# A change to a kernel

A Trainium2 kernel in raw Bass. Each change is traced through the code before it is run; then its result is given, and at the end why.

## The inputs

From the reference program:

~~~python
kernel_name = 'mk_flamingo_gated_d2_seqx_r8_74b1d4'
~~~

The reference program's inputs, by name, type and shape:

~~~text
x: float32 [4, 256, 256]
itok_BxS_13_99985: int32 [4, 256]
ctx_2048: float32 [4, 256, 256]
g_xattn: float32 [2]
g_ffn: float32 [2]
L0_ffn_w_gate: float32 [1024, 256]
L0_ffn_w_up: float32 [1024, 256]
L0_ffn_w_down: float32 [256, 1024]
L1_xattn_Wq: float32 [256, 2048]
L1_xattn_Wk: float32 [256, 2048]
L1_xattn_Wv: float32 [256, 2048]
L1_xattn_Wo: float32 [2048, 256]
L1_ffn_gate_w: float32 [32, 256]
L1_ffn_gate_bias: float32 [32]
L1_ffn_fc1_w: float32 [128, 256]
L1_ffn_fc2_w: float32 [256, 128]
L1_ffn_w1: float32 [32, 128, 128]
L1_ffn_w2: float32 [32, 128, 128]
L1_ffn_shared_up_w: float32 [512, 256]
L1_ffn_shared_down_w: float32 [256, 512]
~~~

## The kernel

This version passes the check below. Parts that the changes do not touch are left out, as marked.

~~~python
import concourse.bass as bass
from concourse import mybir
from contextlib import ExitStack
def flamingo_two_layer_kernel(nc, x, ids, ctx_t, g_xattn, g_ffn, w_gate_t, w_up_t, w_down_t,
                              w_qk, w_v, w_o, gate_w_t, gate_bias, fc1_t, fc2_t, w1_t, w2_t,
                              shared_up_t, shared_down_t, consts, cw_scratch, out, batches):
    F32, F32R, BF16, I32 = mybir.dt.float32, mybir.dt.float32r, mybir.dt.bfloat16, mybir.dt.int32
    ALU, ACT, AX = mybir.AluOpType, mybir.ActivationFunctionType, mybir.AxisListType
    P = 128
    T, D = x.shape
    NB = batches
    S = T // NB
    NT = T // P
    DC = D // P
    NG = 2
    GN = NT // NG
    GT = T // NG
    INTER = w_gate_t.shape[1]
    IC = INTER // P
    NH = w_qk.shape[0]
    E = gate_w_t.shape[1]
    NGRP, TOPG, TOPK = 4, 2, 8
    EG = E // NGRP
    SI = shared_up_t.shape[1]
    SC = SI // P
    LN_EPS, Q_EPS = 1e-5, 1e-5
    ROUTED_SCALE = 2.5
    TOK_PER_EXPERT = 12500 // NB
    ROUND = 12582912.0
    RSQRT_GUESS = float(0x5F3759DF - 2**31)
    QK_SCALE = float(P) ** -0.5
    W_COUNT = float(INTER * D)
    ctx = ExitStack()
    with ctx:
        def sb(name, shape, dt=F32, where=None):
            return (where or ctx).enter_context(nc.sbuf_tensor(name, shape, dt))
        def sem(name):
            return ctx.enter_context(nc.semaphore(name))
# ... lines 39 to 142 left out
        before = sb("before", [P, NGRP, NGRP], F32, region)
# ... lines 144 to 166 left out
        ps = ctx.enter_context(nc.psum_tensor("ps", [P, 8, 512], F32))
# ... lines 168 to 186 left out
        y0_filled, y0_taken = sem("y0_filled"), sem("y0_taken")
        wsum_done, wtot_filled, wscale_done, w_ternary = (
            sem("wsum_done"), sem("wtot_filled"), sem("wscale_done"), sem("w_ternary"))
        q1_ready, q1T_filled, q1T_done = sem("q1_ready"), sem("q1T_filled"), sem("q1T_done")
        had_copied = sem("had_copied")
        gate_filled, up0_filled, silu_done, inner_done = sem("gate_filled"), sem("up0_filled"), sem("silu_done"), sem("inner_done")
        fly_step, fly_done = sem("fly_step"), sem("fly_done")
        scales_ready = sem("scales_ready")
        fT_filled, fT_hi_done, fT_done = sem("fT_filled"), sem("fT_hi_done"), sem("fT_done")
        had_filled, s2_ready, q2_done, q2_clipped = sem("had_filled"), sem("s2_ready"), sem("q2_done"), sem("q2_clipped")
        q2T_filled, q2T_done, y1_filled, y1_taken = sem("q2T_filled"), sem("q2T_done"), sem("y1_filled"), sem("y1_taken")
        small_split = sem("small_split")
        qk_split, wv_split, wo_split = sem("qk_split"), sem("wv_split"), sem("wo_split")
        unit_filled, hi_done, lo_done = sem("unit_filled"), sem("hi_done"), sem("lo_done")
        max_done, exp_done, rsum_done, probs_done = sem("max_done"), sem("exp_done"), sem("rsum_done"), sem("probs_done")
        y2_filled, y2_taken = sem("y2_filled"), sem("y2_taken")
        su_hi_done, su_split = sem("su_hi_done"), sem("su_split")
        logit_filled, sc_done = sem("logit_filled"), sem("sc_done")
        xl_filled, xl_hi_done, xl_done = sem("xl_filled"), sem("xl_hi_done"), sem("xl_done")
        su_filled, su_relu, su_taken = sem("su_filled"), sem("su_relu"), sem("su_taken")
        y3_filled, y3_taken = sem("y3_filled"), sem("y3_taken")
        cw_ready, cwT_filled, cwT_done = sem("cw_ready"), sem("cwT_filled"), sem("cwT_done")
        w1_split = sem("w1_split")
        up_filled, relu_done, wa_done, e_z_done, down_done = (
            sem("up_filled"), sem("relu_done"), sem("wa_done"), sem("e_z_done"), sem("down_done"))
        yl_done, y4_filled, y4_taken = sem("yl_done"), sem("y4_filled"), sem("y4_taken")
        block = ctx.enter_context(nc.Block())
        STEP = ["S0", "S1", "Y0", "S2", "K0", "S3", "K1", "T0", "Y1", "T1", "V0", "T2",
                "Q0", "Q1", "T3", "O0", "V1", "O1"]
        RING = [u for u in STEP if u[0] != "Y"]
        BANK = {u: p % 4 for p, u in enumerate(RING)}
        RING0 = ["K0", "K1", "S0", "S1", "V0", "V1", "Z0", "T0", "T1", "S2", "S3", "Q0", "T2", "Q1", "T3", "O0", "O1"]
        BANK0 = {u: p % 4 for p, u in enumerate(RING0)}
        FIRST = ["K0", "K1", "V0", "V1", "V2", "V3", "Q0"]
        BEFORE_1 = len(FIRST) + len(RING0) - len(RING)
        LOOPED = NH // 4 * 4 - 4
        SPLITS = sum(u[0] != "S" for u in RING)
        def ring_of(i):
            if i == 0:
                return RING0
            if i == NH - 1:
                return [u for u in RING if u[0] not in "QKV"]
            return [u for u in RING if u[0] != "V"] if i == NH - 2 else RING
        def splits_of(i):
            return [u for u in ring_of(i) if u[0] != "S"]
        def filled(i, u, at=None):
            if at == NH - 1:
                return BEFORE_1 + len(RING) * (NH - 2) + len(ring_of(NH - 2)) + ring_of(at).index(u) + 1
            return i * len(RING) + ((BEFORE_1 if at != 0 else len(FIRST)) + ring_of(at).index(u) + 1)
        def split(i, u, at=None):
            if at == NH - 1:
                return BEFORE_1 + SPLITS * (NH - 2) + len(splits_of(NH - 2)) + splits_of(at).index(u) + 1
            return i * SPLITS + ((BEFORE_1 if at != 0 else len(FIRST)) + splits_of(at).index(u) + 1)
        def place(u, j):
            if u == "Z0":
                return "Q1", 0
            if u[0] == "V":
                return "V" + str(2 * (j % 2) + int(u[1])), 1 - j // 2
            return u, 1 - j % 2 if u[0] in "QK" else j % 2
        def split_before(i, u, at=None):
            if at == NH - 1:
                return split(NH - 2, u, NH - 2)
            if at == 1:
                return split(0, u, 0)
            return i * SPLITS + (split(0, u) - SPLITS)
        STAGES = [("G", 0), ("U", 0), ("C", 3), ("H", 2), ("F", 1), ("D", 3)]
        AFTER = {0: [("A", 0)], 1: [("A", 1)], 2: [("A", 2)], NT: [("N", 0)], NT + 1: [("A", 3), ("X", 0)],
                 NT + 2: [("X", 1), ("N", 1)]}
        STARTS = [["K0"], ["K1"], ["S0", "S1", "V0", "V1"]]
        REST = RING0[sum(len(us) for us in STARTS):]
        FFN = [("Q", 0)]
        for i in range(NT + 2):
            if i == GN - 1:
                FFN.append(("Q", 1))
            FFN += [(u, i - behind) for u, behind in STAGES if 0 <= i - behind < NT]
            FFN += AFTER.get(i, [])
        FFN += [("C", NT - 1), ("X", 1), ("D", NT - 1), ("X", 2), ("N", 1)]
        PAIRS = [4, 2, 6, 0]
        pair_of, user_before = {}, {}
        on_pair = [u for u in FFN if u[0] not in "DX"]
        for k, u in enumerate(on_pair):
            pair_of[u] = PAIRS[k % 4]
            user_before[u] = on_pair[k - 4] if k >= 4 else None
        XL_BANK = [3, 0]
        Y3_BANK = [0, 1, 3, 0]
        Y0_PAIR = [6, 0, 2, 6, 0, 2, 6, 0]
        pair_of["N", 1], user_before["N", 1] = pair_of["H", NT - 1], ("H", NT - 1)
        FIRST_OF = [(0, 1), (2, 3), (4, 5), (6,)]
        first_bank = {m: pair_of["A", n] + m % 2 for n, ms in enumerate(FIRST_OF) for m in ms}
        @block.sync
        def _(sp):
            sp.dma_start(xr[:, 0:GN, :], x[0:GT, :].rearrange("(n p) d -> p n d", p=P)).then_inc(ld_x[0], 16)
            sp.dma_start(cst[:, :, :], consts).then_inc(ld_const, 16)
            sp.dma_start(cT_raw[:, :, :], ctx_t.rearrange("(c p) n -> p c n", p=P)).then_inc(ld_ctx, 16)
            sp.dma_start(xr[:, GN:NT, :], x[GT:T, :].rearrange("(n p) d -> p n d", p=P)).then_inc(ld_x[1], 16)
            sp.dma_start(ids_row[:, :], ids.rearrange("(a t) -> a t", a=1).broadcast_to([P, T])).then_inc(ld_ids, 16)
            sp.dma_start(ids_col[:, :], ids.rearrange("(n p) -> p n", p=P),
                         allow_slow_non_contiguous=True).then_inc(ld_ids, 16)
            sp.dma_start(gl[:, 0:2], g_xattn.rearrange("(a t) -> a t", a=1).broadcast_to([P, 2])).then_inc(ld_gates, 16)
            sp.dma_start(gl[:, 2:4], g_ffn.rearrange("(a t) -> a t", a=1).broadcast_to([P, 2])).then_inc(ld_gates, 16)
            for i, (w, c) in enumerate(((w_gate_t, DC), (w_up_t, DC), (w_down_t, IC))):
                sp.dma_start(wraw[i][:, :].rearrange("p (c n) -> p c n", c=c),
                             w.rearrange("(c p) n -> p c n", p=P)).then_inc(ld_w[i], 16)
            for i in range(2):
                sp.dma_start(wqk_raw[i][:, :, :, :], w_qk[i]).then_inc(ld_qk[i], 16)
                sp.dma_start(wv_raw[i][:, :, :], w_v[i]).then_inc(ld_wv[i], 16)
                sp.dma_start(wo_raw[i][:, :], w_o[i]).then_inc(ld_wo[i], 16)
            sp.dma_start(fc1_raw[:, :, :], fc1_t.rearrange("(c p) n -> p c n", p=P)).then_inc(ld_small, 16)
            sp.dma_start(gw_raw[:, :, :], gate_w_t.rearrange("(c p) n -> p c n", p=P)).then_inc(ld_small, 16)
            sp.dma_start(fc2[:, :], fc2_t).then_inc(ld_small, 16)
            sp.dma_start(gbias[:, :], gate_bias.rearrange("(a t) -> a t", a=1).broadcast_to([P, E])).then_inc(ld_small, 16)
            def reload(i, j, pair):
                b = j % 2
                sp.wait_ge(qk_split, i + 1)
                sp.dma_start(wqk_raw[b][:, :, :, :], w_qk[i + 2]).then_inc(ld_qk[b], 16)
                if pair is not None:
                    sp.wait_ge(wv_split, pair + 1)
                    sp.dma_start(wv_raw[j // 2][:, :, :], w_v[pair + 2]).then_inc(ld_wv[j // 2], 16)
                sp.wait_ge(wo_split, i + 1)
                sp.dma_start(wo_raw[b][:, :], w_o[i + 2]).then_inc(ld_wo[b], 16)
            with sp.Fori(0, LOOPED // 4) as i:
                for j in range(4):
                    reload(i * 4 + j, j, None if j % 2 else i * 2 + j // 2)
            for j in range(2):
                reload(LOOPED + j, j, None)
            sp.wait_ge(y2_filled, 4)
            sp.dma_start(su_raw[:, :, :], shared_up_t.rearrange("(c p) n -> p c n", p=P)).then_inc(ld_shared, 16)
            sp.dma_start(sd[:, :, :], shared_down_t.rearrange("(c p) n -> p c n", p=P)).then_inc(ld_shared, 16)
            for i in range(2):
                sp.dma_start(w1_raw[i][:, :, :], w1_t[2 * i:2 * i + 2].rearrange("e p n -> p e n")).then_inc(ld_w1[i], 16)
                sp.dma_start(w2[i][:, :, :], w2_t[2 * i:2 * i + 2].rearrange("e p n -> p e n")).then_inc(ld_w2[i], 16)
            sp.wait_ge(cwT_done, 1)
            for n in range(NT):
                sp.dma_start(cw_scratch[:, n * P:(n + 1) * P],
                             cwT[(n % GN) * E:(n % GN + 1) * E, (n // GN) * P:(n // GN + 1) * P]).then_inc(cw_stored, 16)
            sp.wait_ge(cw_stored, 16 * NT)
            for j in range(4):
                sp.dma_start(cw_row[j][:, :], cw_scratch[j:j + 1, :].broadcast_to([P, T])).then_inc(ld_cw[j], 16)
            with sp.Fori(0, E // 4 - 1) as i:
                for b in range(2):
                    sp.wait_ge(w1_split, i * 2 + b + 1)
                    sp.dma_start(w1_raw[b][:, :, :], w1_t[bass.ds(i * 4 + (2 * b + 4), 2)].rearrange("e p n -> p e n")).then_inc(ld_w1[b], 16)
                    for j in (2 * b, 2 * b + 1):
                        sp.wait_ge(wa_done, i * 4 + j + 1)
                        sp.dma_start(cw_row[j][:, :], cw_scratch[bass.ds(i * 4 + (j + 4), 1), :].broadcast_to([P, T])).then_inc(ld_cw[j], 16)
                    sp.wait_ge(down_done, i * 4 + 2 * b + 2)
                    sp.dma_start(w2[b][:, :, :], w2_t[bass.ds(i * 4 + (2 * b + 4), 2)].rearrange("e p n -> p e n")).then_inc(ld_w2[b], 16)
            for g in range(NG):
                sp.wait_ge(y4_taken, GN * (g + 1))
                sp.dma_start(out[g * GT:(g + 1) * GT, :].rearrange("(n p) d -> p n d", p=P),
                             xr[:, g * GN:(g + 1) * GN, :]).then_inc(out_stored, 16)
            sp.wait_ge(out_stored, 16 * NG)
# ... lines 339 to 341 left out
            def own(ins):
                steps[0] += 1
                ins.then_inc(pool_step, 1)
                pool.wait_ge(pool_step, steps[0])
            nc.gpsimd.memset(ones[:, :], 1.0).then_inc(set_up, 1)
            nc.gpsimd.memset(zeros[:, :].bitcast(F32), 0.0).then_inc(set_up, 1)
            def high(dst, src):
                return nc.gpsimd.tensor_tensor(dst, src, zeros[:, 0:1].bitcast(F32).to_broadcast([P, src.shape[1]]), ALU.add)
# ... lines 350 to 353 left out
            def first_weights():
                for b in range(2):
                    pool.wait_ge(ld_qk[b], 16)
                    own(nc.gpsimd.tensor_copy(wqk_hi[b][:, :, :, :], wqk_raw[b][:, :, :, :]))
                    nc.gpsimd.tensor_tensor(wqk_lo[b][:, :, :, :], wqk_raw[b][:, :, :, :],
                                            wqk_hi[b][:, :, :, :].bitcast(F32), ALU.subtract).then_inc(qk_split, 1)
                pool.wait_ge(ld_wv[0], 16)
                own(nc.gpsimd.tensor_copy(wv_hi[:, :, :], wv_raw[0][:, :, :]))
                nc.gpsimd.tensor_tensor(wv_lo[:, :, :], wv_raw[0][:, :, :], wv_hi[:, :, :].bitcast(F32), ALU.subtract).then_inc(wv_split, 1)
# ... lines 363 to 387 left out
            def attend(i):
                for b in range(NB):
                    pool.wait_ge(rsum_done, i * NB + b + 1)
                    nc.gpsimd.tensor_tensor(probs[:, b, :, :], probs[:, b, :, :],
                                            rsum[:, b, :].unsqueeze(2).to_broadcast([P, 2, S]), ALU.mult).then_inc(probs_done, 1)
            def split_weights(par, load, qk, count):
                if qk:
                    pool.wait_ge(ld_qk[par], load + 32)
                    high(wqk_hi[par][:, :, :, :].rearrange("p w c n -> p (w c n)"), wqk_raw[par][:, :, :, :].rearrange("p w c n -> p (w c n)")).then_inc(pool_step, 1)
                pool.wait_ge(ld_wo[par], load + 16)
                high(wo_hi[par][:, :], wo_raw[par][:, :]).then_inc(pool_step, 1)
                pool.wait_ge(pool_step, count)
                if qk:
                    nc.gpsimd.tensor_tensor(wqk_lo[par][:, :, :, :], wqk_raw[par][:, :, :, :],
                                            wqk_hi[par][:, :, :, :].bitcast(F32), ALU.subtract).then_inc(qk_split, 1)
                nc.gpsimd.tensor_tensor(wo_lo[par][:, :], wo_raw[par][:, :], wo_hi[par][:, :].bitcast(F32),
                                        ALU.subtract).then_inc(wo_split, 1)
            def split_values(b, load, read, count):
                pool.wait_ge(ld_wv[b], load)
                pool.wait_ge(unit_filled, read)
                high(wv_hi[:, :, :].rearrange("p c n -> p (c n)"), wv_raw[b][:, :, :].rearrange("p c n -> p (c n)")).then_inc(pool_step, 1)
                pool.wait_ge(pool_step, count)
                nc.gpsimd.tensor_tensor(wv_lo[:, :, :], wv_raw[b][:, :, :], wv_hi[:, :, :].bitcast(F32), ALU.subtract).then_inc(wv_split, 1)
# ... lines 411 to 433 left out
            def split_w1(b, landed, count):
                pool.wait_ge(ld_w1[b], landed)
                high(w1_hi[b][:, :, :].rearrange("p e n -> p (e n)"), w1_raw[b][:, :, :].rearrange("p e n -> p (e n)")).then_inc(pool_step, 1)
                pool.wait_ge(pool_step, count)
                nc.gpsimd.tensor_tensor(w1_lo[b][:, :, :], w1_raw[b][:, :, :], w1_hi[b][:, :, :].bitcast(F32),
                                        ALU.subtract).then_inc(w1_split, 1)
# ... lines 440 to 447 left out
        def _(act):
            def norm_hi(k, g, bank):
                act.wait_ge(hT_filled, k * NG + g + 1)
                nc.scalar.activation(hT_hi[:, :, g * GT:(g + 1) * GT], ps[:, bank:bank + 2, :], ACT.Copy).then_inc(hT_hi_done, 1)
            act.wait_ge(ld_ctx, 16)
            nc.scalar.activation(cT_hi[:, :, :], cT_raw[:, :, :], ACT.Copy).then_inc(ctx_hi_done, 1)
            norm_hi(0, 0, 0)
            def sum_weight(i):
                act.wait_ge(ld_w[i], 16)
                return nc.scalar.activation(wq8[i][:, :], wraw[i][:, :], ACT.Abs, accum_out=wsum[:, i:i + 1])
            def first_expert(g):
                act.wait_ge(a_filled, NB * g + 1)
                nc.scalar.activation(a_sel[:, g, :, :], ps[:, 2:4, :], ACT.Copy).then_inc(a_first_copied, 1)
# ... lines 461 to 477 left out
            def tokens_back(g):
                act.wait_ge(q1T_filled, g + 1)
                b = pair_of["Q", g]
                nc.scalar.activation(qT[:, g, :, :], ps[:, b:b + 2, :], ACT.Copy, bias=-ROUND).then_inc(q1T_done, 1)
            def unit_dst(kind, half, par):
                if kind == "Q":
                    return qT_hi[par][:, half * GT:(half + 1) * GT], QK_SCALE
                if kind == "K":
                    return kT_hi[par][:, half * GT:(half + 1) * GT], 1.0
                if kind == "V":
                    return v_hi[par][:, 2 * half:2 * half + 2, :, :].rearrange("p n a d -> p (n a d)"), 1.0
                if kind == "T":
                    return pT_hi[:, half, :, :], 1.0
                return oT_hi[:, half * GT:(half + 1) * GT], 1.0
            def high_part(u, bank, par, at):
                act.wait_ge(unit_filled, at)
                dst, scale = unit_dst(u[0], int(u[1]), par)
                nc.scalar.activation(dst, ps[:, bank, :], ACT.Copy, scale=scale).then_inc(hi_done, 1)
            def attend(i, j, at=None, units=None):
                bank = BANK if at != 0 else BANK0
                for u in units or ring_of(at):
                    if u[0] == "S":
                        b = int(u[1])
                        act.wait_ge(max_done, i * NB + b + 1)
                        for t in range(2):
                            last = nc.scalar.activation(probs[:, b, t, :], ps[:, bank[u], t * S:(t + 1) * S], ACT.Exp,
                                                        bias=nmax[:, b, t:t + 1], accum_out=esum[:, b, t:t + 1])
                        last.then_inc(exp_done, 1)
                    else:
                        name, slot = place(u, j)
                        high_part(name, bank[u], slot, filled(i, u, at))
            tokens_back(0)
            for i in range(NT + 3):
                if i < NT:
                    act.wait_ge(gate_filled, i + 1)
                    b = pair_of["G", i]
                    nc.scalar.activation(inner[:, i % 2, :], ps[:, b:b + 2, :], ACT.Silu, scale=c_gate[:, i:i + 1])\
                        .then_inc(silu_done, 1)
                if i == GN - 1:
                    tokens_back(1)
                if 0 <= i - 3 < NT:
                    act.wait_ge(q2T_filled, i - 2)
                    b = pair_of["C", i - 3]
                    nc.scalar.activation(q2T[:, :, :], ps[:, b:b + 2, :], ACT.Copy, bias=-ROUND).then_inc(q2T_done, 1)
                if 0 <= i - 1 < NT:
                    act.wait_ge(fT_filled, i)
                    b = pair_of["F", i - 1]
                    nc.scalar.activation(fT_hi[:, :, :], ps[:, b:b + 2, :], ACT.Copy).then_inc(fT_hi_done, 1)
                if 0 <= i - 2 < NT:
                    act.wait_ge(s2_ready, i - 1)
                    b = pair_of["H", i - 2]
                    nc.scalar.activation(q2[:, :], ps[:, b:b + 2, :], ACT.Copy,
                                         scale=am2[:, i % 2, 2:3], bias=ROUND).then_inc(q2_done, 1)
                for u, n in AFTER.get(i, []):
                    if u == "N":
                        if n == 1:
                            attend(0, 0, 0, ["V0", "V1"])
                        norm_hi(1, n, pair_of["N", n])
                    elif u == "X":
                        attend(0, 0, 0, STARTS[n])
                    else:
                        for m in FIRST_OF[n]:
                            high_part(FIRST[m], first_bank[m], 0, m + 1)
            attend(0, 0, 0, ["S0", "S1"] + REST)
# ... lines 542 to 563 left out
            def expert(e, j, first):
                act.wait_ge(up_filled, e + (j + 1))
                if not (first and j < 2):
                    act.wait_ge(e_z_done, e + (j - 1))
                nc.scalar.activation(e_relu[j % 2][:, :], ps[:, 4 + 2 * (j % 2):6 + 2 * (j % 2), :], ACT.Relu).then_inc(relu_done, 1)
# ... lines 569 to 576 left out
        def _(dve):
            steps = [0]
            V = nc.vector
            def own(ins):
                steps[0] += 1
                ins.then_inc(dve_step, 1)
                dve.wait_ge(dve_step, steps[0])
            def stats(n):
                return V.bn_stats(st[:, n, :], xr[:, n, :])
            def factors(t0, t1):
                for n in range(t0, t1):
                    last = V.bn_aggr(mv[:, n, :], st[:, n, :])
                own(last)
                v, y, t = ln_v[:, t0:t1], ln_y[:, t0:t1], ln_t[:, t0:t1]
                own(V.tensor_scalar(v, mv[:, t0:t1, 1], LN_EPS, None, ALU.add))
                own(V.tensor_scalar(ln_i[:, t0:t1], v.bitcast(I32), 1, None, ALU.logical_shift_right))
                own(V.tensor_scalar(y.bitcast(I32), ln_i[:, t0:t1], -1.0, RSQRT_GUESS, ALU.mult, ALU.add))
                for _ in range(3):
                    own(V.scalar_tensor_tensor(t, y, 0.5, y, ALU.mult, ALU.mult))
                    own(V.tensor_tensor(t, t, v, ALU.mult))
                    own(V.scalar_tensor_tensor(y, t, 1.5, y, ALU.subtract, ALU.mult))
            def scaled(g):
                for n in range(g * GN, (g + 1) * GN):
                    last = V.tensor_scalar(h[:, n, :], xr[:, n, :], mv[:, n, 0:1], ln_y[:, n:n + 1], ALU.subtract, ALU.mult)
                return last
            def norm(g, counted=0):
                for n in range(g * GN + counted, (g + 1) * GN):
                    last = stats(n)
                own(last)
                factors(g * GN, (g + 1) * GN)
                return scaled(g)
            def norm_lo(k, g, bank):
                dve.wait_ge(hT_hi_done, k * NG + g + 1)
                s = slice(g * GT, (g + 1) * GT)
                V.tensor_tensor(hT_lo[:, :, s], ps[:, bank:bank + 2, :], hT_hi[:, :, s].bitcast(F32), ALU.subtract).then_inc(hT_done, 1)
            dve.wait_ge(ld_x[0], 16)
            norm(0).then_inc(h_ready, 1)
# ... lines 614 to 626 left out
            def gates_and_means():
                dve.wait_ge(tanh_done, 1)
                own(V.tensor_scalar(tgm[:, :, :], tgm[:, :, :], tg[:, 0:1], None, ALU.mult))
                dve.wait_ge(wtot_filled, 1)
                own(V.tensor_scalar(wmean[:, :], ps[:, 7, 0:3], 1.0 / W_COUNT, Q_EPS, ALU.mult, ALU.max))
                V.tensor_scalar(fdown[:, :], wmean[:, 2:3], tg[:, 2:3], 1.0 / 128.0, ALU.mult, ALU.mult)
                V.reciprocal(wscale[:, :], wmean[:, :]).then_inc(wscale_done, 1)
# ... lines 634 to 653 left out
            def add_experts(tiles, counted=None):
                before = {}
                for e in range(NB):
                    for n in tiles:
# ... lines 658 to 667 left out
                        else:
                            ins.then_inc(y0_taken, 1)
                    if e == 0 and counted is not None:
                        dve.wait_ge(y0_taken, counted + 1)
                        stats(counted)
            def quantise(g):
# ... lines 674 to 687 left out
                V.tensor_scalar(c_gate[:, s], am_c[:, s], wmean[:, 0:1], None, ALU.mult).then_inc(scales_ready, 1)
            def low_part(u, bank, par, at):
                dve.wait_ge(hi_done, at)
                kind, half = u[0], int(u[1])
                s, n = slice(half * GT, (half + 1) * GT), slice(2 * half, 2 * half + 2)
                src = ps[:, bank, :]
                if kind == "Q":
                    ins = V.scalar_tensor_tensor(qT_lo[par][:, s], src, QK_SCALE, qT_hi[par][:, s].bitcast(F32),
                                                 ALU.mult, ALU.subtract)
                elif kind == "K":
                    ins = V.tensor_tensor(kT_lo[par][:, s], src, kT_hi[par][:, s].bitcast(F32), ALU.subtract)
                elif kind == "V":
                    ins = V.tensor_tensor(v_lo[par][:, n, :, :].rearrange("p n a d -> p (n a d)"), src,
                                          v_hi[par][:, n, :, :].rearrange("p n a d -> p (n a d)").bitcast(F32), ALU.subtract)
                elif kind == "T":
                    ins = V.tensor_tensor(pT_lo[:, half, :, :].rearrange("p c q -> p (c q)"), src,
                                          pT_hi[:, half, :, :].rearrange("p c q -> p (c q)").bitcast(F32), ALU.subtract)
                else:
                    ins = V.tensor_tensor(oT_lo[:, s], src, oT_hi[:, s].bitcast(F32), ALU.subtract)
                ins.then_inc(lo_done, 1)
            def take_max(i, u, bank, at=None):
                dve.wait_ge(unit_filled, filled(i, u, at))
                V.tensor_reduce(nmax[:, int(u[1]), :], ps[:, bank, :].rearrange("p (t k) -> p t k", t=2), AX.X, ALU.max,
                                negate=True).then_inc(max_done, 1)
            def invert_sum(i, b):
                dve.wait_ge(exp_done, i * NB + b + 1)
                V.reciprocal(rsum[:, b, :], esum[:, b, :]).then_inc(rsum_done, 1)
            def attend(i, j, at=None):
                units = ring_of(at)
                for u in [v for v in units if v[0] == "S"] + [v for v in units if v[0] != "S"]:
                    if u[0] == "S":
                        take_max(i, u, BANK[u], at)
                    else:
                        name, slot = place(u, j)
                        low_part(name, BANK[u], slot, split(i, u, at))
                    for b in {"S1": [0], "S2": [1, 2], "K0": [3], "T0": [] if "K0" in units else [3]}.get(u, []):
                        invert_sum(i, b)
            def attend_first(units):
                for u in units:
                    if u[0] == "r":
                        invert_sum(0, int(u[1]))
                    elif u[0] == "S":
                        take_max(0, u, BANK0[u], 0)
                    else:
                        name, slot = place(u, 0)
                        low_part(name, BANK0[u], slot, split(0, u, 0))
# ... lines 734 to 742 left out
            for i in range(NT + 3):
# ... lines 744 to 748 left out
                if i < NT:
                    b = pair_of["U", i]
                    dve.wait_ge(silu_done, i + 1)
                    dve.wait_ge(up0_filled, i + 1)
# ... lines 753 to 758 left out
                if 0 <= i - 2 < NT:
                    n = i - 2
                    b, a = pair_of["H", n], am2[:, n % 2, :]
                    dve.wait_ge(had_filled, n + 1)
                    own(V.tensor_reduce(a[:, 0:1], ps[:, b:b + 2, :], AX.XY, ALU.max, apply_absolute_value=True))
# ... lines 764 to 767 left out
                if 0 <= i - 3 < NT:
                    n = i - 3
                    dve.wait_ge(y1_filled, n + 1)
                    dve.wait_ge(dve_step, steps[0])
                    V.scalar_tensor_tensor(xr[:, n, :], ps[:, pair_of["C", n], 0:D], am2[:, n % 2, 3:4], xr[:, n, :],
                                           ALU.mult, ALU.add).then_inc(y1_taken, 1)
                if 0 <= i - 1 < NT:
                    n = i - 1
                    b = pair_of["F", n]
                    dve.wait_ge(fT_hi_done, n + 1)
                    V.tensor_tensor(fT_lo[:, :, :].rearrange("p c t -> p (c t)"), ps[:, b:b + 2, :].rearrange("p a n -> p (a n)"),
                                    fT_hi[:, :, :].rearrange("p c t -> p (c t)").bitcast(F32), ALU.subtract).then_inc(fT_done, 1)
                if 0 <= i - 2 < NT:
                    dve.wait_ge(q2_done, i - 1)
                    V.tensor_scalar(q2[:, :], q2[:, :], ROUND + 127.0, ROUND - 128.0, ALU.min, ALU.max).then_inc(q2_clipped, 1)
                if 0 <= i - 3 < NT:
                    dve.wait_ge(y1_taken, i - 2)
                    last = stats(i - 3)
                if i == NT + 2:
                    own(last)
                    factors(GN, NT)
                    scaled(1).then_inc(h_ready, 1)
                for u, n in AFTER.get(i, []):
                    if u == "N":
                        if n == 1:
                            attend_first(["S0", "V0", "V1"])
                        norm_lo(1, n, pair_of["N", n])
                    elif u == "X":
                        if n == 0:
                            attend_first(["K0"])
                    else:
                        for m in FIRST_OF[n]:
                            low_part(FIRST[m], first_bank[m], 0, m + 1)
            attend_first(["S1", "r0", "r1", "Z0", "T0", "T1", "S2", "S3", "r2", "Q0", "r3"] + REST[REST.index("T2"):])
# ... lines 802 to 866 left out
            def expert(e, j, landed, first):
                up = ps[:, 4 + 2 * (j % 2):6 + 2 * (j % 2), :].rearrange("p b t -> p (b t)")
                dve.wait_ge(relu_done, e + (j + 1))
                dve.wait_ge(ld_cw[j], landed)
                V.scalar_tensor_tensor(e_wa[j % 2][:, :], up, 0.0, cw_row[j][:, :], ALU.max, ALU.mult).then_inc(wa_done, 1)
                dve.wait_ge(wa_done, e + (j + 1))
                if not (first and j < 2):
                    dve.wait_ge(down_done, e + (j - 1))
                V.tensor_tensor(e_z[j % 2][:, :], e_wa[j % 2][:, :], e_relu[j % 2][:, :], ALU.mult).then_inc(e_z_done, 1)
            for j in range(4):
                expert(0, j, 16, True)
            with dve.Fori(1, E // 4) as i:
                for j in range(4):
                    expert(i * 4, j, i * 16 + 16, False)
            dve.wait_ge(y3_taken, NT)
            for n in range(NT):
                dve.wait_ge(y4_filled, n // 2 + 1)
                V.scalar_tensor_tensor(xr[:, n, :], ps[:, 4 + n // 2, (n % 2) * D:(n % 2 + 1) * D], tg[:, 3:4], xr[:, n, :],
                                       ALU.mult, ALU.add).then_inc(y4_taken, 1)
        @block.tensor
        def _(pe):
            mm = nc.tensor.matmul
            def product(dst, lhs, rhs, first=True, last=True, check=True):
                (l_hi, l_lo), (r_hi, r_lo) = lhs, rhs
                kw = {} if check else {"skip_group_check": True}
                mm(dst, l_lo, r_hi, start=first, stop=False, **kw)
                mm(dst, l_hi, r_lo, start=False, stop=False, **kw)
                return mm(dst, l_hi, r_hi, start=False, stop=last, **kw)
            def both(hi, lo, *at):
                return hi[at], lo[at]
            A = slice(None)
            def transpose_norm(k, g, bank):
                pe.wait_ge(h_ready, k * NG + g + 1)
                for c in range(DC):
                    for j in range(GN):
                        last = nc.tensor.transpose(ps[:, bank + c, j * P:(j + 1) * P], h[:, g * GN + j, c * P:(c + 1) * P], ident)
                last.then_inc(hT_filled, 1)
            def unit(u, bank, par, j=0):
                kind, half = u[0], int(u[1])
                dst = ps[:, bank, :]
                s = slice(half * GT, (half + 1) * GT)
                if kind in "QK":
                    w = "QK".index(kind)
                    src = (hT_hi, hT_lo) if kind == "Q" else (cT_hi, cT_lo)
                    for c in range(DC):
                        last = product(dst, both(wqk_hi[par], wqk_lo[par], A, w, c, A), both(*src, A, c, s), c == 0, c == DC - 1)
                elif kind == "V":
                    for n in range(2):
                        t = half * 2 + n
                        for c in range(DC):
                            last = product(dst[:, n * 2 * P:(n + 1) * 2 * P], both(cT_hi, cT_lo, A, c, slice(t * P, (t + 1) * P)),
                                           both(wv_hi, wv_lo, A, c, A), c == 0, c == DC - 1)
                elif kind == "S":
                    for t in range(2):
                        q0 = half * S + t * P
                        last = product(dst[:, t * S:(t + 1) * S], both(qT_hi[par], qT_lo[par], A, slice(q0, q0 + P)),
                                       both(kT_hi[par], kT_lo[par], A, slice(half * S, (half + 1) * S)))
                elif kind == "T":
                    for k in range(2):
                        for t in range(2):
                            last = nc.tensor.transpose(dst[:, k * S + t * P:k * S + (t + 1) * P],
                                                       probs[:, half, t, k * P:(k + 1) * P], ident)
                else:
                    pair = j // 2
                    for b in (2 * half, 2 * half + 1):
                        for k in range(2):
                            last = product(dst[:, (b % 2) * S:(b % 2 + 1) * S], both(v_hi[pair], v_lo[pair], A, 2 * b + k, par, A),
                                           both(pT_hi, pT_lo, A, b, k, A), k == 0, k == 1)
                last.then_inc(unit_filled, 1)
            w_gate = wq8[0][:, :].rearrange("p (c n) -> p c n", c=DC)
            w_up = wq8[1][:, :].rearrange("p (c n) -> p c n", c=DC)
            w_down = wq8[2][:, :].rearrange("p (c n) -> p c n", c=IC)
            freed = {"Q": q1T_done, "G": silu_done, "U": inner_done, "C": y1_taken, "H": q2_done, "F": fT_done,
                     "A": lo_done, "N": hT_done}
            def fill(u, n):
                if u != "D":
                    b, user = pair_of[u, n], user_before[u, n]
                    if user:
                        done = user[1] + 1
                        if user[0] == "A":
                            done = FIRST_OF[user[1]][-1] + 1
                        elif user[0] == "N":
                            done += NG
                        pe.wait_ge(freed[user[0]], done)
                    else:
                        pe.wait_ge(a_taken, (NB - 1) * NG)
                        if b in Y0_PAIR:
                            pe.wait_ge(y0_taken, NT - Y0_PAIR[::-1].index(b))
                if u == "Q":
                    pe.wait_ge(q1_ready, n + 1)
                    for c in range(DC):
                        for j in range(GN):
                            last = nc.tensor.transpose(ps[:, b + c, j * P:(j + 1) * P], qtok[:, j, c * P:(c + 1) * P], ident)
                    last.then_inc(q1T_filled, 1)
                elif u in "GU":
                    pe.wait_ge(q1T_done, n // GN + 1)
                    pe.wait_ge(scales_ready, n // GN + 1)
                    pe.wait_ge(w_ternary, 1 if u == "G" else 2)
                    w = w_gate if u == "G" else w_up
                    for half in range(2):
                        for d in range(DC):
                            last = mm(ps[:, b + half, :], qT[:, n // GN, d, n % GN * P:(n % GN + 1) * P],
                                      w[:, d, half * 512:(half + 1) * 512], start=(d == 0), stop=(d == DC - 1))
                    last.then_inc(gate_filled if u == "G" else up0_filled, 1)
                elif u == "F":
                    pe.wait_ge(fly_done, n + 1)
                    for c in range(IC):
                        last = nc.tensor.transpose(ps[:, b + c // 4, (c % 4) * P:(c % 4 + 1) * P], inner[:, n % 2, c * P:(c + 1) * P], ident)
                    last.then_inc(fT_filled, 1)
                elif u == "H":
                    pe.wait_ge(fT_done, n + 1)
                    pe.wait_ge(had_copied, 1)
                    for k in range(IC // 2):
                        dst = ps[:, b + k // 2, (k % 2) * 2 * P:(k % 2 + 1) * 2 * P]
                        for m, part in enumerate((fT_lo, fT_hi)):
                            for a in range(2):
                                last = mm(dst, part[:, 2 * k + a, :], had[:, a, :], start=(m + a == 0), stop=(m + a == 2))
                    last.then_inc(had_filled, 1)
                elif u == "N":
                    transpose_norm(1, n, b)
                elif u == "A":
                    pe.wait_ge(qk_split, 1)
                    pe.wait_ge(wv_split, 1)
                    if n >= 3:
                        pe.wait_ge(hT_done, NG + n - 2)
                    for m in FIRST_OF[n]:
                        unit(FIRST[m], first_bank[m], 0)
                elif u == "C":
                    pe.wait_ge(q2_clipped, n + 1)
                    for c in range(IC):
                        last = nc.tensor.transpose(ps[:, b + c // 4, (c % 4) * P:(c % 4 + 1) * P], q2[:, c * P:(c + 1) * P], ident)
                    last.then_inc(q2T_filled, 1)
                else:
                    pe.wait_ge(q2T_done, n + 1)
                    pe.wait_ge(w_ternary, 3)
                    for c in range(IC):
                        last = mm(ps[:, pair_of["C", n], 0:D], q2T[:, c, :], w_down[:, c, :], start=(c == 0), stop=(c == IC - 1))
                    last.then_inc(y1_filled, 1)
            pe.wait_ge(ld_const, 16)
            transpose_norm(0, 0, 0)
            pe.wait_ge(ctx_done, 1)
            for g in range(NG):
                pe.wait_ge(hT_done, g + 1)
                for e in range(NB):
                    if e >= 2 or g:
                        before_e = (e - 2) % NB
                        before_g = g if e >= 2 else g - 1
                        if before_e == 0:
                            pe.wait_ge(a_first_copied, before_g + 1)
                        else:
                            pe.wait_ge(a_taken, (NB - 1) * before_g + before_e)
                    for f in range(DC):
                        for c in range(DC):
                            last = product(ps[:, 2 + 2 * (e % 2) + f, :],
                                           both(cT_hi, cT_lo, A, c, slice(e * S + f * P, e * S + (f + 1) * P)),
                                           both(hT_hi, hT_lo, A, c, slice(g * GT, (g + 1) * GT)), c == 0, c == DC - 1)
                    last.then_inc(a_filled, 1)
                    if g == 0 and e == 1:
                        transpose_norm(0, 1, 0)
                    if g == 0 and e == 2:
                        pe.wait_ge(set_up, 2)
                        pe.wait_ge(wsum_done, 1)
                        mm(ps[:, 7, 0:3], ones[:, :], wsum[:, :], start=True, stop=True).then_inc(wtot_filled, 1)
            for g in range(NG):
                pe.wait_ge(z_done, g + 1)
                for n in range(g * GN, (g + 1) * GN):
                    if n == NT - 1:
                        fill("Q", 0)
                    if n == 0:
                        pe.wait_ge(wscale_done, 1)
                    elif n == 2:
                        pe.wait_ge(a_taken, (NB - 1) * NG)
                    elif n >= 3:
                        pe.wait_ge(y0_taken, n - 2)
                    for b in range(2):
                        for c in range(DC):
                            last = product(ps[:, Y0_PAIR[n] + b, :],
                                           both(z_hi, z_lo, A, g, c, slice((n - g * GN) * P, (n - g * GN + 1) * P)),
                                           both(cT_hi, cT_lo, A, c, slice(b * 2 * S, (b + 1) * 2 * S)), c == 0, c == DC - 1)
                    last.then_inc(y0_filled, 1)
            def add_head(half, par, o_split, w_split, final=False):
                pe.wait_ge(wo_split, w_split)
                pe.wait_ge(lo_done, o_split)
                for n in range(half * GN, (half + 1) * GN):
                    last = product(ps[:, 4 + n // 2, (n % 2) * D:(n % 2 + 1) * D],
                                   both(oT_hi, oT_lo, A, slice(n * P, (n + 1) * P)), (wo_hi[par][:, :], wo_lo[par][:, :]),
                                   False, final and n % 2 == 1, check=False)
                    if final and n % 2:
                        last.then_inc(y2_filled, 1)
            def attend(i, j, pair, at=None, order=None):
                units = ring_of(at)
                before_step = ring_of(at - 1 if at else None)
                bank = BANK0 if at == 0 else BANK
                bank_before = BANK0 if at == 1 else BANK
                for u in order or STEP:
                    if u[0] == "Y":
                        add_head(int(u[1]), 1 - j % 2, split_before(i, "O" + u[1], at), i)
                        continue
                    if u not in units:
                        continue
                    earlier = [v for v in units[:units.index(u)] if bank[v] == bank[u]]
                    if not earlier and at == 0:
                        pe.wait_ge(y1_taken, NT - 1)
                        pe.wait_ge(fT_done, NT)
                    elif not earlier:
                        pe.wait_ge(lo_done, split_before(i, [v for v in before_step if bank_before[v] == bank[u]][-1], at))
                    elif earlier[-1][0] == "S":
                        pe.wait_ge(exp_done, i * NB + int(earlier[-1][1]) + 1)
                    else:
                        pe.wait_ge(lo_done, split(i, earlier[-1], at))
                    if u in ("S0", "S2"):
                        if at == 0:
                            pe.wait_ge(lo_done, len(FIRST) if u == "S0" else split(0, "Z0", 0))
                        else:
                            pe.wait_ge(lo_done, split_before(i, "Q" + str(int(u[1]) // 2), at))
                    if u == "Z0":
                        pe.wait_ge(hT_done, 2 * NG)
                    if u == "K0":
                        pe.wait_ge(qk_split, i + 2)
                    if u == "V0":
                        pe.wait_ge(wv_split, pair + 2)
                    if u[0] == "T":
                        pe.wait_ge(probs_done, i * NB + int(u[1]) + 1)
                    if u[0] == "O":
                        pe.wait_ge(lo_done, split(i, "T" + str(2 * int(u[1]) + 1), at))
                    name, slot = place(u, j)
                    unit(name, bank[u], slot, j)
            for u, n in FFN[1:]:
                if u == "X":
                    attend(0, 0, 0, 0, STARTS[n])
                else:
                    fill(u, n)
            attend(0, 0, 0, 0, REST)
            pe.wait_ge(y1_taken, NT)
            pe.wait_ge(hT_done, 2 * NG)
            for b in range(4):
                mm(ps[:, 4 + b, :], zeros[:, 0:P], zeros[:, :], start=True, stop=False, skip_group_check=True)
            for j in range(1, 4):
                attend(j, j, j // 2, j)
            with pe.Fori(1, LOOPED // 4) as i:
                for j in range(4):
                    attend(i * 4 + j, j, i * 2 + j // 2)
            for j in range(4):
                attend(LOOPED + j, j, (LOOPED + j) // 2, LOOPED + j)
            for half in range(2):
                add_head(half, 1, split(NH - 1, "O" + str(half), NH - 1), NH, final=True)
            pe.wait_ge(lo_done, split(NH - 1, "O1", NH - 1))
            pe.wait_ge(small_split, 1)
            transpose_norm(2, 0, 0)
            pe.wait_ge(y2_taken, NT)
            transpose_norm(2, 1, 4)
            for g in range(NG):
                pe.wait_ge(hT_done, 2 * NG + g + 1)
                for n in range(g * GN, (g + 1) * GN):
                    for c in range(DC):
                        last = product(ps[:, 2, n * E:(n + 1) * E], both(hT_hi, hT_lo, A, c, slice(n * P, (n + 1) * P)),
                                       both(gw_hi, gw_lo, A, c, A), c == 0, c == DC - 1)
                last.then_inc(logit_filled, 1)
            for g in range(NG):
                for c in range(DC):
                    last = product(ps[:, XL_BANK[g], :], both(fc1_hi, fc1_lo, A, c, A),
                                   both(hT_hi, hT_lo, A, c, slice(g * GT, (g + 1) * GT)), c == 0, c == DC - 1)
                last.then_inc(xl_filled, 1)
            pe.wait_ge(su_split, 1)
            for n in range(NG * SC):
                g, m = n // SC, n % SC
                if g:
                    pe.wait_ge(su_taken, n - SC + 1)
                for c in range(DC):
# ... lines 1136 to 1156 left out
            def up(e, j, split_count, free):
                pe.wait_ge(w1_split, split_count)
                if free:
                    pe.wait_ge(wa_done, e + (j - 1))
                    pe.wait_ge(relu_done, e + (j - 1))
                w = both(w1_hi[j // 2 % 2], w1_lo[j // 2 % 2], A, j % 2, A)
                for t in range(2):
                    last = product(ps[:, 4 + 2 * (j % 2) + t, :], w, both(xl_hi, xl_lo, A, slice(t * 512, (t + 1) * 512)))
                last.then_inc(up_filled, 1)
            def experts(e, i, final):
                for j in range(4):
                    if not (final and j >= 2):
                        up(e, j + 2, i * 2 + ((j + 2) // 2 + 1), True)
                    pe.wait_ge(e_z_done, e + (j + 1))
                    pe.wait_ge(ld_w2[j // 2], i * 16 + 16)
                    for t in range(2):
                        last = mm(ps[:, t, :], w2[j // 2][:, j % 2, :], e_z[j % 2][:, t * 512:(t + 1) * 512],
                                  start=False, stop=final and j == 3, skip_group_check=True)
                    last.then_inc(down_done, 1)
# ... lines 1176 to 1188 left out
def kernel(**inputs):
# ... lines 1190 to 1193 left out
    B, S, D = a["x"].shape
    T, P = B * S, 128
    heads = a["L1_xattn_Wq"].shape[1] // P
    def head_columns(w):
        return w.reshape(D // P, P, heads, P).transpose(2, 1, 0, 3)
# ... lines 1199 to 1226 left out
    args = [nc.dram_tensor(k, v.shape, mybir.dt.from_np(v.dtype), kind="ExternalInput").ap() for k, v in arrays.items()]
    experts = a["L1_ffn_gate_w"].shape[0]
    scratch = nc.dram_tensor("cw_scratch", (experts, T), mybir.dt.float32, kind="Internal").ap()
    out = nc.dram_tensor("out", (T, D), mybir.dt.float32, kind="ExternalOutput").ap()
# ... lines 1231 to 1234 left out
~~~

## The check

Each version is built for the chip and then run in the instruction-level simulator with its race detector on. The run must end, and the outputs must be finite and agree with the reference within bounds. A version can fail by a data race, a semaphore race, a deadlock, NaN or inf, wrong values, a read of memory that it has not written, or a refusal by the build. The simulator fills memory that was never written with NaN and refuses most reads of bytes that still belong to an earlier tile.

## Change 1, to the kernel above

~~~diff
--- before.py
+++ after.py
@@ -262,15 +262,14 @@
             FFN += AFTER.get(i, [])
         FFN += [("C", NT - 1), ("X", 1), ("D", NT - 1), ("X", 2), ("N", 1)]
         PAIRS = [4, 2, 6, 0]
-        pair_of, user_before = {}, {}
-        on_pair = [u for u in FFN if u[0] not in "DX"]
-        for k, u in enumerate(on_pair):
-            pair_of[u] = PAIRS[k % 4]
-            user_before[u] = on_pair[k - 4] if k >= 4 else None
+        pair_of, user_before, last_user = {}, {}, {}
+        for k, u in enumerate(u for u in FFN if u[0] not in "DX"):
+            pair_of[u] = {("C", NT - 1): 6, ("N", 1): 4}.get(u, PAIRS[k % 4])
+            user_before[u] = last_user.get(pair_of[u])
+            last_user[pair_of[u]] = u
         XL_BANK = [3, 0]
         Y3_BANK = [0, 1, 3, 0]
         Y0_PAIR = [6, 0, 2, 6, 0, 2, 6, 0]
-        pair_of["N", 1], user_before["N", 1] = pair_of["H", NT - 1], ("H", NT - 1)
         FIRST_OF = [(0, 1), (2, 3), (4, 5), (6,)]
         first_bank = {m: pair_of["A", n] + m % 2 for n, ms in enumerate(FIRST_OF) for m in ms}
         @block.sync
@@ -938,16 +937,18 @@
             w_down = wq8[2][:, :].rearrange("p (c n) -> p c n", c=IC)
             freed = {"Q": q1T_done, "G": silu_done, "U": inner_done, "C": y1_taken, "H": q2_done, "F": fT_done,
                      "A": lo_done, "N": hT_done}
+            def wait_freed(user):
+                done = user[1] + 1
+                if user[0] == "A":
+                    done = FIRST_OF[user[1]][-1] + 1
+                elif user[0] == "N":
+                    done += NG
+                pe.wait_ge(freed[user[0]], done)
             def fill(u, n):
                 if u != "D":
                     b, user = pair_of[u, n], user_before[u, n]
                     if user:
-                        done = user[1] + 1
-                        if user[0] == "A":
-                            done = FIRST_OF[user[1]][-1] + 1
-                        elif user[0] == "N":
-                            done += NG
-                        pe.wait_ge(freed[user[0]], done)
+                        wait_freed(user)
                     else:
                         pe.wait_ge(a_taken, (NB - 1) * NG)
                         if b in Y0_PAIR:
@@ -1066,8 +1067,7 @@
                         continue
                     earlier = [v for v in units[:units.index(u)] if bank[v] == bank[u]]
                     if not earlier and at == 0:
-                        pe.wait_ge(y1_taken, NT - 1)
-                        pe.wait_ge(fT_done, NT)
+                        wait_freed(last_user[bank[u] // 2 * 2])
                     elif not earlier:
                         pe.wait_ge(lo_done, split_before(i, [v for v in before_step if bank_before[v] == bank[u]][-1], at))
                     elif earlier[-1][0] == "S":
~~~

### Trace

1. The diff, hunk by hunk.
   - Hunk 1 rebuilds `pair_of` and `user_before`, and adds `last_user`, a map from PSUM bank pair (0, 2, 4, 6) to its latest user. The list `on_pair` and the separate override of `("N", 1)` go. Two keys are pinned: `("C", NT - 1)` to 6 and `("N", 1)` to 4.
   - Hunk 2 moves the computation of `done` and the wait on `freed[...]` out of `fill` into `wait_freed(user)`.
   - Hunk 3, in `attend` with `at == 0` and no `earlier`, replaces waits `y1_taken >= NT - 1` and `fT_done >= NT` by `wait_freed(last_user[bank[u] // 2 * 2])`. It touches banks 0 to 3 and semaphores `y1_taken`, `fT_done`, `lo_done`.

2. Sizes. `norm_hi` copies `ps[:, bank:bank + 2, :]` into `hT_hi[:, :, g * GT:(g + 1) * GT]`, so DC = 2 and GT = 512. With NG = 2, T = 1024, NT = 8 and GN = 4. `fill("G")` writes two 512-column halves, so INTER = 1024 and IC = 8.

3. Hunk 1, the list without D and X, numbered by k:
   - Q0 0; G0 1, U0 2, A0 3.
   - G1 4, U1 5, F0 6, A1 7.
   - G2 8, U2 9, H0 10, F1 11, A2 12.
   - Q1 13, G3 14, U3 15, C0 16, H1 17, F2 18.
   - The i = 4 to 7 trips have five each: G4 19 to F3 23, then 24 to 28, 29 to 33, and G7 34, U7 35, C4 36, H5 37, F6 38.
   - i = 8: C5 39, H6 40, F7 41, N0 42. i = 9: C6 43, H7 44, A3 45. Tail: C7 46, N1 47.

4. Does the pin of C7 move it? 46 % 4 = 2 and `PAIRS[2]` is 6, so the pin gives the value it already had. N1 by default would be 47 % 4 = 3, pair 0; the old override put it on H7's pair, and 44 % 4 = 0 gives pair 4. The pin gives 4 too. Every bank assignment is unchanged, hence `first_bank` as well: A0 on 0/1, A1 on 0/1, A2 on 4/5, A3 on bank 2 alone (`FIRST_OF[3]` is `(6,)`).

5. Does `user_before` change? Through k = 46 the pairs cycle with period 4, so the last user of a pair is exactly entry k - 4, and `last_user.get` gives None for k = 0 to 3. Middle trip: H2, k = 22, pair 6, finds F2 at 18, as before. C7 finds N0 at 42. N1 on pair 4 finds H7, the value that was assigned by hand. `user_before` is read before `last_user` is overwritten, so no entry names itself. The maps are equal.

6. The final `last_user`: pair 0 is C6, pair 2 is A3, pair 6 is C7, pair 4 is N1. The dictionary is complete before any engine body is traced, so `attend` sees these final values, whichever X is being emitted.

7. Hunk 2. `wait_freed` contains the same lines in the same order, with `pe`, `freed`, `FIRST_OF` and `NG` in scope, and it is defined before `fill` and `attend` are called. For N0 it gives 1 + 2 = 3 on `hT_done`, as before C7 in the old code. The None branch with `a_taken` and `y0_taken` stays. No emitted wait differs here. `on_pair` has no other use in the printed lines.

8. Hunk 3, which units reach the branch. RING0 is K0, K1, S0, S1, V0, V1, Z0, T0, ..., with banks 0, 1, 2, 3, 0, 1, 2, 3. Only K0, K1, S0 and S1 have no `earlier`. K0 and K1 look up pair 0: C6, `y1_taken >= 7`. S0 and S1 look up pair 2: A3, `done = 6 + 1`, `lo_done >= 7`.

9. Removed waits: `fT_done >= 8` on K0, K1, S0, S1, and `y1_taken >= 7` on S0, S1. Is any of them needed on its own?
   - Banks 0/1 before K0 and K1: C6 transposes into both banks, ACT reads them before `q2T_done`, D6 waits `q2T_done >= 7` and writes bank 0, DVE reads that and raises `y1_taken` to 7. K0 and K1 still wait 7. Bank 1's last reader, ACT's q2T copy, is ordered before D6 on PE itself.
   - Bank 2 before S0: F7 wrote it, then A3 (Q0's first unit) wrote it. A3's readers are ACT's `high_part` and DVE's `low_part`; the latter waits `hi_done >= 7` and then makes `lo_done` 7. S0 waits 7.
   - Bank 3 before S1: A3 does not touch it, so its last user is really F7, and `lo_done >= 7` names the wrong user. Is F7 still ordered?

10. Following bank 3. `fill("A", 3)` has `user_before` = F7, so PE executes `wait_freed(("F", 7))`, that is `fT_done >= 8`, before A3 is issued. `AFTER[NT + 1]` lists A3 ahead of X0, and S0 and S1 come in X2, later in PE's program. `fT_done` is raised by DVE's `fT_lo` subtraction over `ps[:, b:b + 2, :]`, which itself waited `fT_hi_done >= 8`. Both readers of bank 3 are therefore finished before anything PE issues after that wait. The semaphore wait, not mere queue order, carries it; H7 waits the same value too. Closed by the A3 wait.

11. For S0 and S1 dropping `y1_taken >= 7`: that wait protects pair 0, which they do not write, and K0, earlier on PE, has made it anyway. The Trainium skill's PSUM page makes two engines on one bank and quadrant a collision, and asks for guarding by bank. Each of banks 0 to 3 has such a guard after step 10.

12. Can the new `lo_done >= 7` hang or be met early? Only DVE raises `lo_done`, once per `low_part`. The seven FIRST parts come in AFTER trips 0, 1, 2 and NT + 1, so the seventh is A3's, before `attend_first(["K0"])` makes 8. S0 already carried `pe.wait_ge(lo_done, len(FIRST))`, value 7, and keeps it. For S1, which follows S0, it is already met. DVE needs nothing from S0 to reach A3's low part: that part needs `hi_done` 7 from ACT after A3 on PE, and A3 precedes X0. No cycle.

13. Operands of S0: `qT_hi` and `qT_lo` from Q0, and K from FIRST's K0, all covered by `lo_done` 7. V0 and V1 take `earlier` K0 and K1 and wait `lo_done` through `split`; unchanged. REST starts at Z0, whose bank 2 has S0 before it, so it never reaches the changed branch. No new operand, buffer or engine access appears.

14. Weighing. The maps are identical, the helper emits the same waits, and the dropped waits are implied by ones PE has already passed. The riskiest access is S1's write of bank 3, now guarded by a wait naming A3 while F7 was the true last user; the `fT_done >= 8` wait emitted in `fill("A", 3)` closes it. The forecast is a pass.

Verdict before the run: it passes the check (chance of passing: 96 in 100).

### Result

The version passed the check.

## Why change 1 passed

A near version failed with a data race:

~~~text
PsumBankConflict: PSUM bank conflict (core 0): PE WRITE(ps) and the earlier Activation READ(ps) both use PSUM bank 0, partitions 0-31, and nothing orders them: the earlier instruction is Activation instruction #54 and engine PE is only synchronized with Activation instructions through #53.
Prior Instruction I-740 : ACT Activation wait:S[s2_ready]>=8 out=[dt.float32@q2_set:[[1024, 128], [1, 1024]]] in=[dt.float32@ps_set:[[4096, 128], [1, 1024]], 12582912, dt.float32@am2_set+6:[[8, 128], [1, 1]], 0] func=ActivationFunctionType.Copy  update:S[q2_done]++1
[cut]
~~~

From that version to this one (the hunks that bear on the fault; one other is left out):

~~~diff
--- before.py
+++ after.py
@@ -250,5 +250,5 @@
                 return split(0, u, 0)
             return i * SPLITS + (split(0, u) - SPLITS)
-        STAGES = [("G", 0), ("H", 2), ("C", 3), ("U", 0), ("F", 1), ("D", 3)]
+        STAGES = [("G", 0), ("U", 0), ("C", 3), ("H", 2), ("F", 1), ("D", 3)]
         AFTER = {0: [("A", 0)], 1: [("A", 1)], 2: [("A", 2)], NT: [("N", 0)], NT + 1: [("A", 3), ("X", 0)],
                  NT + 2: [("X", 1), ("N", 1)]}
@@ -263,13 +263,12 @@
         FFN += [("C", NT - 1), ("X", 1), ("D", NT - 1), ("X", 2), ("N", 1)]
         PAIRS = [4, 2, 6, 0]
-        pair_of, user_before = {}, {}
-        on_pair = [u for u in FFN if u[0] not in "DX"]
-        for k, u in enumerate(on_pair):
-            pair_of[u] = PAIRS[k % 4]
-            user_before[u] = on_pair[k - 4] if k >= 4 else None
+        pair_of, user_before, last_user = {}, {}, {}
+        for k, u in enumerate(u for u in FFN if u[0] not in "DX"):
+            pair_of[u] = {("C", NT - 1): 6, ("N", 1): 4}.get(u, PAIRS[k % 4])
+            user_before[u] = last_user.get(pair_of[u])
+            last_user[pair_of[u]] = u
         XL_BANK = [3, 0]
         Y3_BANK = [0, 1, 3, 0]
         Y0_PAIR = [6, 0, 2, 6, 0, 2, 6, 0]
-        pair_of["N", 1], user_before["N", 1] = pair_of["H", NT - 1], ("H", NT - 1)
         FIRST_OF = [(0, 1), (2, 3), (4, 5), (6,)]
         first_bank = {m: pair_of["A", n] + m % 2 for n, ms in enumerate(FIRST_OF) for m in ms}
@@ -1067,6 +1068,5 @@
                     earlier = [v for v in units[:units.index(u)] if bank[v] == bank[u]]
                     if not earlier and at == 0:
-                        pe.wait_ge(y1_taken, NT - 1)
-                        pe.wait_ge(fT_done, NT)
+                        wait_freed(last_user[bank[u] // 2 * 2])
                     elif not earlier:
                         pe.wait_ge(lo_done, split_before(i, [v for v in before_step if bank_before[v] == bank[u]][-1], at))
~~~

The place most likely to break was the first write of banks 0 to 3 in `attend(0, ...)`. The two fixed waits there are gone, and `wait_freed(last_user[bank[u] // 2 * 2])` stands in their place. By recount, C6 (k = 43) is the last user of pair 0, so K0 and K1 wait `y1_taken` 7. A3 (k = 45) is the last of pair 2, so S0 and S1 wait `lo_done` 7. S1's bank 3 was last used by F7, and A3's own `fill` waits `fT_done` 8 first.

The near version put H before C in `STAGES` and kept the fixed waits. There H7 falls on k = 43, pair 0, and C6 on pair 4. K0 then waits `y1_taken` 7 and `fT_done` 8, neither of which covers ACT's read of H7, which raises `q2_done` to 8. C7's wait on `q2_clipped` comes only after X0. The message names that read (`s2_ready` >= 8) and bank 0; the PE write is likely K0's. The rule, that two engines on one PSUM bank and quadrant must be ordered, comes from the message and the PSUM page. Here the stage order puts C6 back on pair 0, and the wait is looked up from the bank map.

The trace in hindsight. The forecast was right. Steps 8 to 10 decided it: the last users of pairs 0 and 2, and F7 on bank 3 closed by the `fT_done` 8 wait before A3. Recounted: k = 41 for F7, 43 for C6, 44 for H7, 45 for A3, 46 for C7, 47 for N1, and A3's Q0 unit on bank 2. Step 12's doubt about a hang and step 10's about bank 3 are settled for the simulator by the pass; behaviour on a chip is not run. Step 2's sizes are inferred without the left-out allocations, and step 12's statement that only `low_part` raises `lo_done` is checked against the printed lines alone.

To carry over. When reordering stages or replacing fixed semaphore waits in a kernel that assigns PSUM banks by rotation, recompute the last user of each bank pair and check that the next writer's wait covers that user's last reader, including the pair's second bank.
